# A change to a kernel

A Trainium2 kernel in raw Bass. Each change is traced through the code before it is run; then its result is given, and at the end why.

## The inputs

From the reference program:

~~~python
kernel_name = 'mk_conv_attn_hybrid_d4_conv_nhwc768_r4_2fae20'
~~~

The reference program's inputs, by name, type and shape:

~~~text
x: float32 [4, 16, 16, 192]
L0_conv_in_proj_w: float32 [192, 192]
L0_conv_conv_w: float32 [96, 1, 3, 3]
L0_conv_conv_b: float32 [96]
L0_conv_x_proj_w: float32 [4, 44, 96]
L0_conv_dt_projs_w: float32 [4, 96, 12]
L0_conv_dt_projs_b: float32 [4, 96]
L0_conv_A_logs: float32 [384, 16]
L0_conv_Ds: float32 [384]
L0_conv_out_norm_g: float32 [96]
L0_conv_out_norm_b: float32 [96]
L0_conv_out_proj_w: float32 [192, 96]
L1_conv_w_qkv: float32 [192, 576]
L1_conv_w_out: float32 [192, 192]
L2_attn_w_qkv: float32 [576, 192]
L2_attn_b_qkv: float32 [576]
L2_attn_w_proj: float32 [192, 192]
L2_attn_b_proj: float32 [192]
L2_attn_w_fc1: float32 [768, 192]
L2_attn_b_fc1: float32 [768]
L2_attn_w_fc2: float32 [192, 768]
L2_attn_b_fc2: float32 [192]
L2_attn_g1: float32 [192]
L2_attn_beta1: float32 [192]
L2_attn_g2: float32 [192]
L2_attn_beta2: float32 [192]
L2_attn_scales: float32 [13]
L2_ffn_gate_w: float32 [16, 192]
L2_ffn_w1: float32 [16, 512, 192]
L2_ffn_w2: float32 [16, 192, 512]
L2_ffn_w3: float32 [16, 512, 192]
L2_ffn_sw1: float32 [1024, 192]
L2_ffn_sw2: float32 [192, 1024]
L2_ffn_sw3: float32 [1024, 192]
L3_attn_w_qkv: float32 [192, 576]
L3_attn_b_qkv: float32 [576]
L3_attn_w_out: float32 [192, 192]
L3_attn_b_out: float32 [192]
L3_ffn_Wr: float32 [8, 192]
L3_ffn_Wi: float32 [8, 768, 192]
L3_ffn_bi: float32 [8, 768]
L3_ffn_Wo: float32 [8, 192, 768]
L3_ffn_bo: float32 [8, 192]
~~~

## The kernel

This version passes the check below. Parts that the changes do not touch are left out, as marked.

~~~python
import concourse.bass as bass
from concourse import mybir
from contextlib import ExitStack
import math
F32 = mybir.dt.float32
BF16 = mybir.dt.bfloat16
F16 = mybir.dt.float16
I16 = mybir.dt.int16
I32 = mybir.dt.int32
U32 = mybir.dt.uint32
ALU = mybir.AluOpType
ACT = mybir.ActivationFunctionType
# ... lines 13 to 17 left out
T = NB * L
C = 192
P = 128
CH = C // 2
NT = T // P
# ... lines 23 to 28 left out
    def sb(self, name, shape, dt=F32):
        return self.stack.enter_context(self.nc.sbuf_tensor(name, shape, dt))
    def ps(self, name, shape, dt=F32):
# ... lines 32 to 60 left out
    def __init__(self, ctx, pre, buffers=None):
        s = lambda n: ctx.sem(f"{pre}_{n}")
        self.stats, self.gmean, self.spread, self.gvar = s("gn_stats"), s("gn_gmean"), s("gn_spread"), s("gn_gvar")
        self.var, self.std, self.scale, self.out = s("gn_var"), s("gn_std"), s("gn_scale"), s("gn_out")
        sb = lambda n, sh: (buffers or ctx).sb(f"{pre}_{n}", sh)
# ... lines 66 to 72 left out
    def vector(self, v, src, dst, ps, ready, order=range(2 * NB)):
# ... lines 74 to 98 left out
    def tensor(self, pe, group, ps, ready=None):
# ... lines 100 to 144 left out
NG = DI // CG
KD = 4
# ... lines 147 to 155 left out
def scan_layer(nc, const, X, D):
    with ExitStack() as stack:
        ctx = Ctx(nc, stack)
# ... lines 159 to 177 left out
        ps = ctx.ps("ps_l1", [P, 8, BANK])
        d_dram = nc.dram_tensor("scan_d", (KD, DI, T), F32, kind="Internal").ap()
        S = lambda n: ctx.sem(f"l1_{n}")
# ... lines 181 to 191 left out
        stored = [S(f"stored{k}") for k in range(KD)]
# ... lines 193 to 197 left out
        turned, stats, var, std, rstd, normed, back, gate, res_ps, res = (
            S("turned"), S("stats"), S("var"), S("std"), S("rstd"), S("normed"), S("back"), S("gate"), S("res_ps"), S("res"))
        STEPS = 2 * NG
# ... lines 201 to 215 left out
        before = inner.sb("before_f", [P, P])
# ... lines 217 to 225 left out
        with nc.Block() as block:
            @block.sync
            def _(sp_):
                for h in range(2):
                    sp_.dma_start(xT[:, h, :], D["xT"][:, h, :]).then_inc(loaded_xT[h], 16)
                sp_.dma_start(group[:, :], D["group"]).then_inc(loaded_g, 16)
                for dst, src in ((w_in, "w_in"), (cw, "cw"), (cb, "cb"), (const["ident"], "ident"), (Dk, "Dk"), (gamma, "out_g"),
                                 (beta, "out_b")):
                    sp_.dma_start(dst[:], D[src]).then_inc(loaded_w, 16)
                for dst, src in ((wdt, "wdt"), (dtw, "dtw"), (dtb, "dtb"), (Alog, "Alog")):
                    sp_.dma_start(dst[:], D[src]).then_inc(loaded_p, 16)
                sp_.dma_start(qw["sc"][:], D["q_scales"].partition_broadcast(P)).then_inc(q_loaded, 16)
                for dst, src in ((wB, "wB"), (wC, "wC"), (before, "before"), (sel, "sel"), (selT, "selT"), (w_out, "w_out0")):
# ... lines 239 to 249 stand in the diff
                pool.memset(pad[:], 0.0).then_inc(cleared, 1)
                pool.memset(const["all"][:, :], 1.0).then_inc(constants, 1)
# ... lines 252 to 254 left out
            def _(v):
# ... lines 256 to 259 left out
                v.tensor_copy(const["identb"][:, :], const["ident"][:, :]).then_inc(constants, 1)
                v.tensor_copy(const["identh"][:, :], const["ident"][:, :]).then_inc(constants, 1)
# ... lines 262 to 278 left out
                v.tensor_copy(const["before"][:, :], before[:, :]).then_inc(constants, 1)
            @block.scalar
            def _(act):
                gn.scalar(act)
                act.wait_ge(loaded_w, 112)
                for n in range(PTAPS):
                    at = TAPS - PTAPS + n
                    act.activation(diag[:, n, :], const["ident"][0:DI, 0:DI], ACT.Copy, scale=cw[:, at:at + 1]).then_inc(diagonal, 1)
# ... lines 287 to 358 left out
        with nc.Block() as block:
            @block.sync
            def _(sync):
                def store(i):
                    sync.wait_ge(d_ready, i + 1)
                    sync.dma_start(d_dram[ORDER[i]], dd[:, i, :]).then_inc(stored[i], 16)
# ... lines 365 to 468 left out
            def _(act):
# ... lines 470 to 494 left out
                def integer(w, i):
# ... lines 496 to 503 left out
                    act.activation(qw[q_weights[w][1]][:, :] if i == 3 else src, src, ACT.Identity if i in (0, 3) else ACT.Relu,
                                   scale=qw["rc"][0:parts, unit:unit + 1] if i == 0 else (1.0 if i == 1 else -1.0),
# ... lines 506 to 613 left out
HE = 16
# ... lines 615 to 618 left out
PAIR = 6 * HE
NG3 = NH // HG
VPAD = 3 * 32
def neighbour_layer(nc, K, X, D):
    with ExitStack() as stack:
        ctx = Ctx(nc, stack)
# ... lines 625 to 648 left out
        ps = ctx.ps("ps_l2", [P, 8, BANK])
        S = lambda n: ctx.sem(f"l2_{n}")
# ... lines 651 to 656 left out
        o_sb, bc, inverse, normed, o_proj, added = S("o_sb"), S("bc"), S("inverse"), S("normed"), S("o_proj"), S("added")
        v_hi, p_act, p_vec, p_low = S("v_hi"), S("p_act"), S("p_vec"), S("p_low")
        lift = ctx.sb("n_lift", [P, 1])
        QS = HE ** -0.5
        ORDER = (0, 2, 1, 3)
        UNITS = 3 * NH // 2
        HEADS = NB * NH
# ... lines 664 to 667 left out
        with nc.Block() as block:
# ... lines 669 to 770 left out
            def _(act):
# ... lines 772 to 775 left out
                def take_high(i):
                    half, o = i // 4, ORDER[i % 4]
                    act.wait_ge(proj, i + 1)
                    act.activation(hi[:, o, half * BANK:(half + 1) * BANK], ps[0:CH, i if i < 4 else 2 + i % 2, :], ACT.Copy,
                                   scale=QS if o < 2 else 1.0).then_inc(high, 1)
# ... lines 781 to 983 left out
def quantised_layer(nc, K, X, D):
    with ExitStack() as stack:
        ctx = Ctx(nc, stack)
        sc, rc, wqk, wv, wp, w1, w2 = (K["q"][n] for n in ("sc", "rc", "wqk", "wv", "wp", "w1", "w2"))
        U = ctx.sb("q_U", [P, NT, C])
# ... lines 989 to 1031 left out
        ps = ctx.ps("ps_l3", [P, 8, BANK])
        S = lambda n: ctx.sem(f"l3_{n}")
# ... lines 1034 to 1038 left out
        taken, late_part, minus, unit = S("taken"), S("late_part"), S("minus"), S("unit")
# ... lines 1040 to 1042 left out
        prob, turned, turned_sb, summed, o_sb = S("prob"), S("turned"), S("turned_sb"), S("summed"), S("o_sb")
# ... lines 1044 to 1049 left out
        HEADS = NB * NH
        GROUP = NH // 2
        LAG = 10
        STEPS = HEADS + LAG + 2
# ... lines 1054 to 1056 left out
        TURN = LAG + NH + 3
# ... lines 1058 to 1061 left out
        with nc.Block() as block:
# ... lines 1063 to 1068 left out
            def _(pool):
# ... lines 1070 to 1111 left out
                for h in range(HEADS):
# ... lines 1113 to 1129 left out
                    if h >= TURN + 4 and h < TURN + 4 + 2 * NH and (h - TURN - 4) % NH < 3:
                        b, part = divmod(h - TURN - 4, NH)
# ... lines 1132 to 1380 left out
            def _(act):
# ... lines 1382 to 1400 left out
                def shift(h):
# ... lines 1402 to 1404 left out
                    act.activation(lt[:, h % 2, :, :].rearrange("p q k -> p (q k)"), ps[:, h % 2, :], ACT.Identity,
                                   scale=kf[:, K_ATTN:K_ATTN + 1], bias=kf[:, K_CENTRE:K_CENTRE + 1]).then_inc(shifted, 1)
# ... lines 1407 to 1655 left out
class Turned:
    def __init__(self, ctx):
        self.turned, self.copied = ctx.sem("uT_turned"), ctx.sem("uT_copied")
    def tensor(self, pe, use, ln, ln_use, U, ps, ident):
        for n in range(4):
            for t in range(4):
                ln.done(pe, ln_use, (n // 2) * 4 + t)
                mm = pe.transpose(ps[0:CH, n, t * P:(t + 1) * P], U[:, (n // 2) * 4 + t, (n % 2) * CH:(n % 2 + 1) * CH],
                                  ident[:, :])
            mm.then_inc(self.turned, 1)
    def scalar(self, act, use, uT, ps):
        for n in range(4):
            act.wait_ge(self.turned, 4 * use + n + 1)
# ... lines 1669 to 1671 left out
CA = P
CB = C - CA
XS = 16.0
WS = 256.0
BS = 2 * P
XW = 3 * P
# ... lines 1678 to 1683 stand in the diff
def expert_layer(nc, K, X, D, ln, pre, use, routed, tiles, gated, R, out=None):
    WU = 2 if gated else 1
    NU = WU * tiles * P
    ND = tiles * C
    PAIRS = tiles // 2
    BANKS = 4 // WU
    NR = NT * routed
    UNIT = 1 / (XS * WS)
    plan = []
    sets = 0
    if gated:
        plan += [Block("shared", q, 0) for q in range(4)]
        sets = 1
    FIRST = len(plan)
    ROUTED = routed + OVER
    plan += [Block("routed", n, sets + n) for n in range(ROUTED)]
    sets += ROUTED
    if gated:
        plan += [Block("shared", q, sets) for q in range(4)]
        sets += 1
    STEPS = len(plan)
# ... lines 1705 to 1709 left out
    begins = [min(b for b in range(STEPS) if plan[b].wset == w) for w in range(sets)]
    ends = [max(b for b in range(STEPS) if plan[b].wset == w) for w in range(sets)]
    NST = 4
    DIRECT = 2 if gated else 3
    EARLY = (FIRST + DIRECT) * PAIRS
# ... lines 1715 to 1721 stand in the diff
        ga = ctx.sb(f"{pre}_ga", [CA, 2, routed], F16)
        gb = ctx.sb(f"{pre}_gb", [2 * CB, 2, routed], F16)
        iota = ctx.sb(f"{pre}_iota", [P, routed])
        first = ctx.sb(f"{pre}_first", [P, routed])
        slots1 = ctx.sb(f"{pre}_slots1", [P, BS], F16)
        seat = ctx.sb(f"{pre}_seat", [P, NT, routed])
        hot = ctx.sb(f"{pre}_hot", [P, 2, NT, BS], F16)
# ... lines 1729 to 1731 left out
        besti = ctx.sb(f"{pre}_besti", [P, NT, 8], U32)
# ... lines 1733 to 1744 left out
        slot = ctx.sb(f"{pre}_slot", [P, 2 * NT], U32)
# ... lines 1746 to 1748 left out
        st_a = [ctx.sb(f"{pre}_sta{a}", [CA, NU]) for a in range(NST)]
        st_b = [ctx.sb(f"{pre}_stb{a}", [2 * CB, NU]) for a in range(NST)]
        st_d = [ctx.sb(f"{pre}_std{a}", [P, ND]) for a in range(NST)]
        wa_hi = [ctx.sb(f"{pre}_wa_hi{a}", [CA, NU], F16) for a in range(2)]
        wa_lo = [ctx.sb(f"{pre}_wa_lo{a}", [CA, NU], F16) for a in range(2)]
        wb_hi = [ctx.sb(f"{pre}_wb_hi{a}", [2 * CB, NU], F16) for a in range(2)]
        wb_lo = [ctx.sb(f"{pre}_wb_lo{a}", [2 * CB, NU], F16) for a in range(2)]
# ... lines 1756 to 1768 stand in the diff
        ps = ctx.ps(f"ps_{pre}", [P, 8, BANK])
        half_bank = lambda n: ps[:, n, 0:PARTS_X * P].bitcast(F16)
        S = lambda n: ctx.sem(f"{pre}_{n}")
# ... lines 1772 to 1779 stand in the diff
        scattered = [S(f"scattered{a}") for a in range(2)]
        comb_turned, comb_sb, bias_ps, bias_added = S("comb_turned"), S("comb_sb"), S("bias_ps"), S("bias_added")
        hi_ab, hi_d, lo_ab, lo_d = S("hi_ab"), S("hi_d"), S("lo_ab"), S("lo_d")
        early_high = S("early_high")
        turned, turned_sb, up, activated, h_full, h_high, h_done, down, taken, added = (
            S("turned"), S("turned_sb"), S("up"), S("activated"), S("h_full"), S("h_high"), S("h_done"), S("down"),
            S("taken"), S("added"))
        gathered = [S(f"gathered{t}") for t in range(NT)]
# ... lines 1788 to 1792 left out
        shared_before = lambda b: sum(p.kind == "shared" for p in plan[:b])
        routed_before = lambda b: sum(p.kind == "routed" for p in plan[:b])
        with nc.Block() as block:
            @block.sync
            def _(sync):
                def load(w):
                    a = w % NST
                    if w >= NST:
                        sync.wait_ge(lo_ab, 2 * (w - NST + 1))
                        sync.wait_ge(lo_d, w - NST + 1)
                    expert, late = source(w)
                    if late is None:
                        rows = lambda n: slice(expert * n, (expert + 1) * n)
                    else:
                        if late == 0:
                            sync.wait_ge(placed, 2)
                        pick_up = sync.value_load(who[0:1, late:late + 1], min_val=0, max_val=routed - 1)
                        rows = lambda n: ds(pick_up * n, n)
                    sync.dma_start(st_a[a][:, :], D[f"{pre}_ua"][rows(CA), :]).then_inc(w_in[a], 16)
                    for half in range(2):
                        sync.dma_start(st_b[a][half * CB:(half + 1) * CB, :], D[f"{pre}_ub"][rows(CB), :]).then_inc(w_in[a], 16)
                    sync.dma_start(st_d[a][:, :], D[f"{pre}_dn"][rows(P), :]).then_inc(w_in[a], 16)
                    if not gated:
                        if w >= 4:
                            sync.wait_ge(activated, tiles * (w - 3))
                        sync.dma_start(bias[:, w % 4, :], D[f"{pre}_b"][rows(P), :]).then_inc(b_in[w % 4], 16)
                def load_rows(n):
# ... lines 1820 to 1833 stand in the diff
                    sync.dma_start(bo[:, :], D[f"{pre}_bo"]).then_inc(loaded, 16)
# ... lines 1835 to 1840 stand in the diff
                    while ahead < sets and begins[ahead - NST] <= b - 1:
                        load(ahead)
# ... lines 1843 to 1853 stand in the diff
                        sync.dma_start(out[t * P:(t + 1) * P, :], X[:, t, :]).then_inc(out_done, 16)
                    sync.wait_ge(out_done, 16 * NT)
            @block.gpsimd
            def _(pool):
                def high(k):
                    b, q = divmod(k, PAIRS)
# ... lines 1860 to 1865 left out
                    src = h32[:, k % 3, :] if gated else act_out[:, k % 3, :]
                    pool.tensor_copy(h_hi[:, b % 2, q, :], src).then_inc(h_high, 1)
# ... lines 1868 to 1874 stand in the diff
                    if n >= 2:
# ... lines 1876 to 1903 stand in the diff
                ln.vector(v, use, X, U, 1e-5)
# ... lines 1905 to 1913 stand in the diff
                for q in (1, 3):
                    v.wait_ge(dense_turned, q + 1)
                    v.tensor_copy(xd[:, q, :, :].rearrange("p a t -> p (a t)"), half_bank(q)).then_inc(dense_sb, 1)
                def split_up(w):
                    a = w % 2
                    v.wait_ge(hi_ab, 2 * w + 1)
                    v.scalar_tensor_tensor(wa_lo[a][:, :], st_a[w % NST][:, :], WS, wa_hi[a][:, :], ALU.mult, ALU.subtract).then_inc(lo_ab, 1)
                    v.wait_ge(hi_ab, 2 * w + 2)
                    v.scalar_tensor_tensor(wb_lo[a][:, :], st_b[w % NST][:, :], WS, wb_hi[a][:, :], ALU.mult, ALU.subtract).then_inc(lo_ab, 1)
                def split_down(w):
                    a = w % 2
                    v.wait_ge(hi_d, w + 1)
                    v.scalar_tensor_tensor(wd_lo[a][:, :], st_d[w % NST][:, :], WS, wd_hi[a][:, :], ALU.mult, ALU.subtract).then_inc(lo_d, 1)
# ... lines 1927 to 1932 left out
                def low(k):
# ... lines 1934 to 1939 left out
                    v.tensor_tensor(h_lo[:, b % 2, q, :], src, h_hi[:, b % 2, q, :], ALU.subtract).then_inc(h_done, 1)
                def take_shared(b):
                    q = plan[b].arg
# ... lines 1943 to 1948 left out
                def combine(q):
                    v.wait_ge(added, shared_before(STEPS) - NT // 2 + 1 + q)
# ... lines 1951 to 1962 stand in the diff
                if gated:
                    step(v.tensor_reduce(mx[:, :], lp, AX.X, ALU.max))
                    step(v.tensor_tensor(lg[:], lp, spread(mx[:, :]), ALU.subtract))
# ... lines 1966 to 1997 left out
                def one_hot(n):
                    if n >= 2:
                        v.wait_ge(turned, n - 1)
# ... lines 2001 to 2053 left out
                if plan[STEPS - 1].kind == "shared":
                    take_shared(STEPS - 1)
                    v.wait_ge(added, shared_before(STEPS))
# ... lines 2057 to 2071 left out
            def _(act):
                def split_up(w):
                    a = w % 2
                    act.wait_ge(w_in[w % NST], 16 * WD * (w // NST + 1))
                    if w >= 2:
                        act.wait_ge(up, PAIRS * (ends[w - 2] + 1))
                    act.activation(wa_hi[a][:, :], st_a[w % NST][:, :], ACT.Copy, scale=WS).then_inc(hi_ab, 1)
                    act.activation(wb_hi[a][:, :], st_b[w % NST][:, :], ACT.Copy, scale=WS).then_inc(hi_ab, 1)
                def split_down(w):
# ... lines 2081 to 2084 left out
                    act.activation(wd_hi[a][:, :], st_d[w % NST][:, :], ACT.Copy, scale=WS).then_inc(hi_d, 1)
                ln.scalar(act, use)
                act.wait_ge(loaded, LOADS)
                act.activation(ga[:, 0, :], ga_f[:, :], ACT.Copy, scale=WS).then_inc(gate_hi, 1)
                act.activation(gb[:, 0, :], gb_f[:, :], ACT.Copy, scale=WS).then_inc(gate_hi, 1)
# ... lines 2090 to 2097 stand in the diff
                split_up(0)
                if gated:
                    act.wait_ge(route, 2)
                    act.activation(lg[:], lg[:], ACT.Exp, scale=UNIT).then_inc(route_act, 1)
# ... lines 2102 to 2104 left out
                def turn_rows(b):
                    n = plan[b].arg
                    act.wait_ge(turned, n + 1)
                    if b >= 2:
                        act.wait_ge(up, PAIRS * (b - 1))
                    if n < DIRECT:
                        act.activation(xt[n % 2][:, 0:2, :].rearrange("p a t -> p (a t)"), ps[:, 4, :], ACT.Copy)
                        act.activation(xt[n % 2][:, 2, :], ps[:, 5, 0:BS], ACT.Copy).then_inc(turned_sb, 1)
                        return
                    act.activation(xt[n % 2][:, :, :].rearrange("p a t -> p (a t)"), half_bank(4 + n % 2), ACT.Copy).then_inc(turned_sb, 1)
# ... lines 2115 to 2123 stand in the diff
                for b in range(STEPS):
                    w = plan[b].wset
                    if ends[w] == b and w + 1 < sets:
                        split_up(w + 1)
                    for q in range(PAIRS):
                        k = b * PAIRS + q
# ... lines 2130 to 2132 left out
                        if gated:
                            act.activation(act_out[:, k % 3, :], ps[:, 2 * (k % 2), :], ACT.Silu, scale=UNIT).then_inc(activated, 1)
                        else:
                            act.wait_ge(b_in[w % 4], 16 * (w // 4 + 1))
                            for i in range(2):
                                act.activation(act_out[:, k % 3, i * BS:(i + 1) * BS], ps[:, k % 4, i * BS:(i + 1) * BS], ACT.Gelu, scale=UNIT,
# ... lines 2139 to 2150 left out
                    if b + 1 < STEPS and plan[b + 1].kind == "routed":
                        turn_rows(b + 1)
                    if b >= 1 and plan[b - 1].kind == "routed":
                        take(b - 1)
                if plan[STEPS - 1].kind == "routed":
                    take(STEPS - 1)
            @block.tensor
            def _(pe):
                keep_busy(pe, K, ps[:, 7, :], 15)
                for q in range(4):
                    pe.wait_ge(row_lo, 2 * (q // 2 + 1))
                    pe.wait_ge(row_hi, 2 * (q // 2 + 1))
# ... lines 2163 to 2169 stand in the diff
                for t in range(NT):
                    out = ps[:, 6, t * routed:(t + 1) * routed]
                    rows = lambda part: xd[:, t // 2, part, (t % 2) * P:(t % 2 + 1) * P]
# ... lines 2173 to 2179 left out
                def turn(b):
                    n = plan[b].arg
                    if n < DIRECT:
                        pe.wait_ge(hot_ready, NT * (n + 1))
                        pe.wait_ge(turned_sb, n)
# ... lines 2185 to 2194 stand in the diff
                        pe.wait_ge(turned_sb, n - 1)
# ... lines 2196 to 2202 stand in the diff
                    a = w % 2
                    if begins[w] == b:
                        pe.wait_ge(lo_ab, 2 * w + 2)
                    if plan[b].kind == "routed":
                        pe.wait_ge(turned_sb, plan[b].arg + 1)
                        x = xt[plan[b].arg % 2]
                    else:
                        x = xd[:, plan[b].arg, :, :]
                    for q in range(PAIRS):
                        k = b * PAIRS + q
# ... lines 2213 to 2226 left out
                def down_block(b):
# ... lines 2228 to 2230 left out
                    pe.wait_ge(h_done, (b + 1) * PAIRS)
                    if b >= 2:
                        if plan[b - 2].kind == "routed":
                            pe.wait_ge(taken, plan[b - 2].arg + 1)
# ... lines 2235 to 2270 left out
                if not gated:
                    pe.wait_ge(picked, 2)
                    pe.wait_ge(activated, 2 * STEPS * PAIRS)
                    pe.wait_ge(turned_sb, ROUTED)
# ... lines 2275 to 2287 left out
GU = GT * P
GD = GT * C
# ... lines 2290 to 2296 stand in the diff
class LastWeights:
    def __init__(self, ctx):
# ... lines 2299 to 2315 left out
    def load(self, sync, D, w):
        if w >= 5:
            sync.wait_ge(self.lo_done, {5: 3, 6: 6, 7: 18}[w])
        a, b, d = self.raw(w)
        sync.dma_start(a, D["g_ua"][w * CA:(w + 1) * CA, :]).then_inc(self.w_in[w], 16)
        for half in range(2):
            sync.dma_start(b[half * CB:(half + 1) * CB, :], D["g_ub"][w * CB:(w + 1) * CB, :]).then_inc(self.w_in[w], 16)
        sync.dma_start(d, D["g_dn"][w * P:(w + 1) * P, :]).then_inc(self.w_in[w], 16)
# ... lines 2324 to 2327 left out
    def high(self, act, n):
# ... lines 2329 to 2333 left out
        act.activation(hi, src, ACT.Copy, scale=WS).then_inc(self.hi_done, 1)
# ... lines 2335 to 2338 left out
def last_layer(nc, K, X, D, ln, use, R, out):
# ... lines 2340 to 2342 left out
    with ExitStack() as stack:
        ctx = Ctx(nc, stack)
        front = ctx.sb("g_front", [P, 2 * NT * C])
        U = front[:, 0:NT * C].rearrange("p (t c) -> p t c", c=C)
        xd = front[:, NT * C:2 * NT * C].bitcast(F16).rearrange("p (q a t) -> p q a t", q=4, a=PARTS_X)
        got = front[:, :].rearrange("p (t j c) -> p t j c", t=NT, j=2)
        U16 = ctx.sb("g_U16", [P, 2, NT, GX], F16)
        row_of = ctx.sb("g_row_of", [P, G_DIRECT, 2], F16)
# ... lines 2351 to 2358 left out
        hot = ctx.sb("g_hot", [P, G_DIRECT, NT, P], F16)
# ... lines 2360 to 2374 left out
        slot = ctx.sb("g_slot", [P, 2 * NT], U32)
# ... lines 2376 to 2381 left out
        xg = [ctx.sb(f"g_xg{a}", [P, XW + 2], F16) for a in range(G_X)]
# ... lines 2383 to 2386 left out
        o_sb = ctx.sb("g_o", [P, G_O, C])
# ... lines 2388 to 2390 left out
        ps = ctx.ps("ps_g", [P, 8, BANK])
        half_bank = lambda n: ps[:, n, 0:PARTS_X * P].bitcast(F16)
        S = lambda n: ctx.sem(f"g_{n}")
        loaded, gate_hi, gate_sb = S("loaded"), S("gate_hi"), S("gate_sb")
        x_in = [S(f"x_in{a}") for a in range(G_X)]
        d_in = [S(f"d_in{a}") for a in range(3)]
        sent = [S(f"sent{a}") for a in range(G_O)]
        named, second, direct_rows = S("named"), S("second"), S("direct_rows")
        row_hi, row_lo, dense_turned, dense_sb = S("row_hi"), S("row_lo"), S("dense_turned"), S("dense_sb")
        logits, route, route_act, top = S("logits"), S("route"), S("route_act"), S("top")
        picked, ranked, placed = S("picked"), S("ranked"), S("placed")
        scattered = [S(f"scattered{a}") for a in range(2)]
        comb_turned, comb_sb, bias_ps, bias_added = S("comb_turned"), S("comb_sb"), S("bias_ps"), S("bias_added")
        hot_ready, up_copied, early_high = S("hot_ready"), S("up_copied"), S("early_high")
        turned, turned_sb, up, activated, h_high, h_done, down, taken = (
            S("turned"), S("turned_sb"), S("up"), S("activated"), S("h_high"), S("h_done"), S("down"), S("taken"))
        gathered = [S(f"gathered{t}") for t in range(NT)]
        combined, out_done = S("combined"), S("out_done")
        counts = ps[:, 6, NR:NR + GE]
        with nc.Block() as block:
            @block.sync
            def _(sync):
# ... lines 2413 to 2423 left out
                def load_down(d):
                    if d == 0:
                        sync.wait_ge(placed, 2)
                        sync.wait_ge(R.lo_done, 3 * GE)
# ... lines 2428 to 2434 left out
                for j in range(2):
                    sync.dma_start(U16[:, j, :, XW:GX], D["g_rows"][:, j, :, :]).then_inc(named, 16)
# ... lines 2437 to 2442 left out
                for a in range(G_O):
                    sync.wait_ge(sent[a], 16 * ((G_BLOCKS + G_O - 1 - a) // G_O))
                for t in range(NT):
                    sync.dma_start(got[:, t, :, :], K["scratch_o"][2 * t * P:2 * (t + 1) * P, :].rearrange("(p j) c -> p j c", j=2)
                                   ).then_inc(gathered[t], 16)
# ... lines 2448 to 2452 left out
            def _(pool):
                def scatter(n):
                    j, t = divmod(n, NT)
                    if n >= 2:
                        pool.wait_ge(scattered[n % 2], 16 * (n // 2))
                    pool.indirect_dma_start(out=K["scratch_g"][:, :],
                                            out_offset=bass.IndirectOffsetOnAxis(ap=slot[:, n:n + 1], axis=0),
                                            in_=U16[:, j, t, :], in_offset=None).then_inc(scattered[n % 2], 16)
                def send(b):
                    pool.wait_ge(taken, b + 1)
                    if b == 0:
                        pool.wait_ge(direct_rows, 16)
                    row = row_of[:, b, :] if b < G_DIRECT else xg[b % G_X][:, XW:XW + 2]
# ... lines 2466 to 2472 stand in the diff
                pool.wait_ge(second, 1)
                pool.wait_ge(named, 32)
                for n in range(2 * NT):
                    scatter(n)
                gone = 0
                for k in range(EARLY, 2 * G_BLOCKS):
# ... lines 2479 to 2483 left out
                    while g == 1 and gone < min(b, (3 * (b - G_DIRECT) + 4) // 2):
                        send(gone)
                        gone += 1
                send(G_BLOCKS - 1)
            @block.vector
            def _(v):
                step = Chain(v, route)
                ln.vector(v, use, X, U, 1e-5)
                for n in range(2):
                    at = slice(n * NT // 2, (n + 1) * NT // 2)
                    v.wait_ge(row_hi, 2 * n + 1)
                    v.scalar_tensor_tensor(U16[:, 0, at, CA:2 * CA], U[:, at, 0:CA], XS, U16[:, 0, at, 0:CA], ALU.mult, ALU.subtract).then_inc(row_lo, 1)
                    v.wait_ge(row_hi, 2 * n + 2)
                    v.scalar_tensor_tensor(U16[:, 0, at, C + CA:2 * C], U[:, at, CA:C], XS, U16[:, 0, at, 2 * CA:C + CA], ALU.mult, ALU.subtract).then_inc(row_lo, 1)
                v.wait_ge(gate_hi, 2)
                v.scalar_tensor_tensor(ga[:, 1, :], ga_f[:, :], WS, ga[:, 0, :], ALU.mult, ALU.subtract).then_inc(gate_sb, 1)
                v.scalar_tensor_tensor(gb[:, 1, :], gb_f[:, :], WS, gb[:, 0, :], ALU.mult, ALU.subtract).then_inc(gate_sb, 1)
# ... lines 2501 to 2503 left out
                def low(k):
# ... lines 2505 to 2509 left out
                    v.tensor_tensor(h_lo[:, b % 2, g, :], act_out[:, k % 3, :], h_hi[:, b % 2, g, :], ALU.subtract).then_inc(h_done, 1)
# ... lines 2511 to 2772 left out
def attention_layer(nc, K, X, D, ln, tr, use, R):
    with ExitStack() as stack:
        ctx = Ctx(nc, stack)
        U = ctx.sb("a_U", [P, NT, C])
# ... lines 2777 to 2791 left out
        ps = ctx.ps("ps_l5", [P, 8, BANK])
        S = lambda n: ctx.sem(f"l5_{n}")
        loaded, biased, proj, evac, vals, v_sb = S("loaded"), S("biased"), S("proj"), S("evac"), S("vals"), S("v_sb")
        scores, peak, expd, norm, normed, turned, turned_sb, out_ps, out_sb, res_ps, res = (
            S("scores"), S("peak"), S("expd"), S("norm"), S("normed"), S("turned"), S("turned_sb"), S("out_ps"), S("out_sb"),
            S("res_ps"), S("res"))
        with nc.Block() as block:
# ... lines 2799 to 2852 left out
            def _(act):
# ... lines 2854 to 2860 left out
                for o in range(4):
                    for half in range(NHALF):
                        n = 2 * o + half
                        act.wait_ge(proj, n + 1)
                        act.activation(qk[:, o, half * BANK:(half + 1) * BANK], ps[0:CH, n % 4, :], ACT.Identity,
                                       scale=C ** -0.5 if o < 2 else 1.0, bias=bqk[:, o:o + 1]).then_inc(evac, 1)
# ... lines 2867 to 2889 left out
            def _(pe):
# ... lines 2891 to 2911 left out
                for n in range(NB + 3):
# ... lines 2913 to 2921 left out
                    if 1 <= n <= NB:
# ... lines 2923 to 2930 left out
                        mm.then_inc(turned, 1)
# ... lines 2932 to 2953 left out
def program(nc, D, out):
    with ExitStack() as stack:
        ctx = Ctx(nc, stack)
# ... lines 2957 to 2964 stand in the diff
                   "wqk": ctx.sb("q_wqk", [CH, 2 * 6 * P], BF16), "wv": ctx.sb("q_wv", [CH, 2 * C], BF16),
                   "wp": ctx.sb("q_wp", [CH, 2 * C]), "w1": ctx.sb("q_w1", [CH, 2 * FF], BF16),
                   "w2": ctx.sb("q_w2", [P, FT * C], BF16), "quantised": ctx.sem("q_quantised")},
             "scratch_clear": ctx.sem("scratch_clear"), "zero": ctx.sb("zero", [P, XW], F16)}
# ... lines 2969 to 2975 left out
        R = LastWeights(ctx)
        if LAYERS > 3:
            expert_layer(nc, K, X, D, ln, "m", 0, 16, 4, True, R)
# ... lines 2979 to 2985 left out
def _layouts(i):
# ... lines 2987 to 3015 left out
    row = np.arange(PAIR)
    head, part, e = row // (3 * HE), row // HE % 3, row % HE
    picks = []
    for at in range(3):
# ... lines 3020 to 3022 left out
    for at in range(3):
# ... lines 3024 to 3028 left out
    slot = np.arange(P)
# ... lines 3030 to 3074 left out
    o["iota"] = con(np.tile(np.arange(16, dtype=np.float32), (P, 1)))
    ch = np.arange(CH)
    p = np.arange(P)
    f = lambda a: con(a.astype(np.float32))
    o["group"] = f((ch[:, None] // 6 == ch[None, :] // 6) / np.float32(6))
    o["selT"] = f((ch[:, None, None] == CG * np.arange(NG)[None, :, None] + p[None, None, :] % CG).transpose(2, 1, 0))
    o["sel"] = f(ch[:, None, None] == CG * np.arange(NG)[None, :, None] + p[None, None, :] % CG)
    o["ident"] = f(np.eye(P))
    o["before"] = f(p[:, None] < p[None, :])
    o["slots1"] = con(np.tile(np.arange(1, BS + 1, dtype=np.float16), (P, 1)))
    o["g_first"] = con(np.tile(P * np.arange(GE, dtype=np.float32), (P, 1)))
# ... lines 3086 to 3092 stand in the diff
    near = (np.arange(HW)[None, :] >= start[:, None]) & (np.arange(HW)[None, :] < start[:, None] + HK)
    i, j = np.divmod(np.arange(T) % L, HW)
    one = np.arange(HW)
# ... lines 3096 to 3098 left out
def kernel(**inputs):
# ... lines 3100 to 3104 left out
    D = {n: nc.dram_tensor(f"in_{n}", a.shape, mybir.dt.from_np(a.dtype), kind="ExternalInput").ap()
# ... lines 3106 to 3110 left out
~~~

## The check

Each version is built for the chip and then run in the instruction-level simulator with its race detector on. The run must end, and the outputs must be finite and agree with the reference within bounds. A version can fail by a data race, a semaphore race, a deadlock, NaN or inf, wrong values, a read of memory that it has not written, or a refusal by the build. The simulator fills memory that was never written with NaN and refuses most reads of bytes that still belong to an earlier tile.

## Change 1, to the kernel above

~~~diff
--- before.py
+++ after.py
@@ -239,11 +239,12 @@
                     sp_.dma_start(dst[:], D[src]).then_inc(loaded_s, 16)
                 sp_.dma_start(X[:, :, :], D["x"].rearrange("(t p) c -> p t c", p=P)).then_inc(loaded_s, 16)
                 sp_.wait_ge(zeroed, 1)
-                sp_.dma_start(const["scratch_x"].rearrange("(p n) c -> p n c", p=P),
+                sp_.dma_start(const["scratch_x"][:, 0:XW].rearrange("(p n) c -> p n c", p=P),
                               const["zero"][:, :].unsqueeze(1).broadcast_to([P, SLOTS // P, XW])).then_inc(const["scratch_clear"], 16)
                 sp_.dma_start(const["scratch_g"][:, 0:XW].rearrange("(p n) c -> p n c", p=P),
                               const["zero"][:, :].unsqueeze(1).broadcast_to([P, G_BLOCKS, XW])).then_inc(const["scratch_clear"], 16)
-                sp_.dma_start(const["scratch_g"][:, XW:XW + 4], D["g_spare"]).then_inc(const["scratch_clear"], 16)
+                sp_.dma_start(const["scratch_g"][:, XW:XW + 4], D["g_spare"][0:G_BLOCKS * P, :]).then_inc(const["scratch_clear"], 16)
+                sp_.dma_start(const["scratch_x"][:, XW:XW + 4], D["g_spare"]).then_inc(const["scratch_clear"], 16)
             @block.gpsimd
             def _(pool):
                 pool.memset(const["zero"][:, :], 0.0).then_inc(zeroed, 1)
@@ -1678,6 +1679,9 @@
 PARTS_X = 3
 OVER = (2 * T - 2) // BS
 SLOTS = (16 + OVER) * BS
+M_X = 5
+M_O = 4
+GX = XW + 32
 class Block:
     def __init__(self, kind, arg, wset):
         self.kind, self.arg, self.wset = kind, arg, wset
@@ -1715,7 +1719,8 @@
     with ExitStack() as stack:
         ctx = Ctx(nc, stack)
         U = ctx.sb(f"{pre}_U", [P, NT, C])
-        U16 = ctx.sb(f"{pre}_U16", [P, NT, XW], F16)
+        U16 = ctx.sb(f"{pre}_U16", [P, 2, NT, GX], F16)
+        row_of = ctx.sb(f"{pre}_row_of", [P, 2, DIRECT, 2], F16)
         xd = ctx.sb(f"{pre}_xd", [P, 4, PARTS_X, BS], F16)
         ga_f = ctx.sb(f"{pre}_ga_f", [CA, routed])
         gb_f = ctx.sb(f"{pre}_gb_f", [2 * CB, routed])
@@ -1756,13 +1761,13 @@
         wd_hi = [ctx.sb(f"{pre}_wd_hi{a}", [P, ND], F16) for a in range(2)]
         wd_lo = [ctx.sb(f"{pre}_wd_lo{a}", [P, ND], F16) for a in range(2)]
         bias = ctx.sb(f"{pre}_bias", [P, 4, tiles])
-        xg = [ctx.sb(f"{pre}_xg{a}", [P, 2, XW], F16) for a in range(3)]
+        xg = [ctx.sb(f"{pre}_xg{a}", [P, 2, XW + 2], F16) for a in range(M_X)]
         xt = [ctx.sb(f"{pre}_xt{a}", [P, PARTS_X, BS], F16) for a in range(2)]
         act_out = ctx.sb(f"{pre}_act", [P, 3, BANK])
         h32 = ctx.sb(f"{pre}_h32", [P, 3, BANK])
         h_hi = ctx.sb(f"{pre}_h_hi", [P, 2, PAIRS, BANK], F16)
         h_lo = ctx.sb(f"{pre}_h_lo", [P, 2, PAIRS, BANK], F16)
-        o_sb = ctx.sb(f"{pre}_o", [P, 2, 2, C])
+        o_sb = ctx.sb(f"{pre}_o", [P, M_O, 2, C])
         got = ctx.sb(f"{pre}_got", [P, NT, 2, C])
         bo = ctx.sb(f"{pre}_bo", [routed, C])
         combT = ctx.sb(f"{pre}_combT", [routed, T])
@@ -1772,8 +1777,9 @@
         loaded, gate_hi, gate_sb = S("loaded"), S("gate_hi"), S("gate_sb")
         w_in = [S(f"w_in{a}") for a in range(NST)]
         b_in = [S(f"b_in{a}") for a in range(4)]
-        x_in = [S(f"x_in{a}") for a in range(3)]
-        stored = [S(f"stored{a}") for a in range(2)]
+        x_in = [S(f"x_in{a}") for a in range(M_X)]
+        sent = [S(f"sent{a}") for a in range(M_O)]
+        named, second, direct_rows = S("named"), S("second"), S("direct_rows")
         row_hi, row_lo, dense_turned, dense_sb = S("row_hi"), S("row_lo"), S("dense_turned"), S("dense_sb")
         logits, route, route_act, top = S("logits"), S("route"), S("route_act"), S("top")
         picked, ranked, placed = S("picked"), S("ranked"), S("placed")
@@ -1820,14 +1826,15 @@
                     if n == DIRECT:
                         for a in range(2):
                             sync.wait_ge(scattered[a], 16 * NT)
-                    if n >= DIRECT + 3:
-                        sync.wait_ge(turned, n - 2)
-                    sync.dma_start(xg[n % 3][:, :, :], K["scratch_x"][n * BS:(n + 1) * BS, :].rearrange("(i p) c -> p i c", p=P)
-                                   ).then_inc(x_in[n % 3], 16)
-                def store(n):
-                    sync.wait_ge(taken, n + 1)
-                    sync.dma_start(K["scratch_y"][n * BS:(n + 1) * BS, :].rearrange("(i p) c -> p i c", p=P),
-                                   o_sb[:, n % 2, :, :]).then_inc(stored[n % 2], 16)
+                    if n >= DIRECT + M_X:
+                        sync.wait_ge(turned, n - M_X + 1)
+                        sync.wait_ge(sent[(n - M_X) % M_O], 32 * ((n - M_X) // M_O + 1))
+                    sync.dma_start(xg[n % M_X][:, :, :], K["scratch_x"][n * BS:(n + 1) * BS, 0:XW + 2].rearrange("(i p) c -> p i c", p=P)
+                                   ).then_inc(x_in[n % M_X], 16)
+                    if n == DIRECT:
+                        for i in range(2):
+                            sync.dma_start(row_of[:, i, :, :], K["scratch_x"][0:DIRECT * BS, XW:XW + 2].rearrange(
+                                "(d i p) c -> i p d c", i=2, p=P)[i]).then_inc(direct_rows, 16)
                 for dst, src in ((ga_f, f"{pre}_ga"), (gb_f, f"{pre}_gb"), (iota, "iota"), (first, "first")):
                     sync.dma_start(dst[:], D[src][:, 0:dst.shape[1]]).then_inc(loaded, 16)
                 if not gated:
@@ -1835,6 +1842,8 @@
                 sync.dma_start(slots1[:, :], D["slots1"]).then_inc(loaded, 16)
                 for w in range(NST):
                     load(w)
+                for j in range(2):
+                    sync.dma_start(U16[:, j, :, XW:GX], D["g_rows"][:, j, :, :]).then_inc(named, 16)
                 clear_last(sync, K)
                 ahead = NST
                 for b in range(-2, STEPS + 2):
@@ -1843,11 +1852,14 @@
                         ahead += 1
                     if 0 <= b + 2 < STEPS and plan[b + 2].kind == "routed" and plan[b + 2].arg >= DIRECT:
                         load_rows(plan[b + 2].arg)
-                    if 0 <= b - 2 < STEPS and plan[b - 2].kind == "routed":
-                        store(plan[b - 2].arg)
-                        if plan[b - 2].arg == ROUTED - 1:
-                            for n in range(2):
-                                R.load(sync, D, n)
+                    if 0 <= b - 2 < STEPS and plan[b - 2].kind == "routed" and plan[b - 2].arg == ROUTED - 1:
+                        for a in range(M_O):
+                            sync.wait_ge(sent[a], 32 * ((ROUTED + M_O - 1 - a) // M_O))
+                        for t in range(NT):
+                            sync.dma_start(got[:, t, :, :], K["scratch_y"][2 * t * P:2 * (t + 1) * P, :].rearrange("(p j) c -> p j c", j=2)
+                                           ).then_inc(gathered[t], 16)
+                        for n in range(2):
+                            R.load(sync, D, n)
                 if out is not None:
                     for t in range(NT):
                         sync.wait_ge(combined, min(2 * t + 3, 2 * NT))
@@ -1868,7 +1880,7 @@
                 def scatter(n):
                     j, t = divmod(n, NT)
                     if n == 0:
-                        pool.wait_ge(K["scratch_clear"], 48)
+                        pool.wait_ge(K["scratch_clear"], 64)
                         pool.wait_ge(row_lo, 4)
                         pool.wait_ge(row_hi, 4)
                         pool.wait_ge(placed, 1)
@@ -1876,28 +1888,26 @@
                         pool.wait_ge(scattered[n % 2], 16 * (n // 2))
                     pool.indirect_dma_start(out=K["scratch_x"][:, :],
                                             out_offset=bass.IndirectOffsetOnAxis(ap=slot[:, n:n + 1], axis=0),
-                                            in_=U16[:, t, :], in_offset=None).then_inc(scattered[n % 2], 16)
-                def gather(t, j):
-                    if t == 0 and j == 0:
-                        for n in range(2):
-                            pool.wait_ge(stored[n], 16 * ((ROUTED + 1 - n) // 2))
-                    pool.indirect_dma_start(out=got[:, t, j, :], out_offset=None, in_=K["scratch_y"][:, :],
-                                            in_offset=bass.IndirectOffsetOnAxis(ap=slot[:, j * NT + t:j * NT + t + 1], axis=0)
-                                            ).then_inc(gathered[t], 16)
-                BACK = {STEPS * PAIRS - 5: 1, STEPS * PAIRS - 4: 3, STEPS * PAIRS - 3: 5, STEPS * PAIRS - 2: 8, STEPS * PAIRS - 1: 11}
-                moved = 0
-                back = 0
+                                            in_=U16[:, j, t, :], in_offset=None).then_inc(scattered[n % 2], 16)
+                def send(n):
+                    pool.wait_ge(taken, n + 1)
+                    if n == 0:
+                        pool.wait_ge(direct_rows, 32)
+                    for i in range(2):
+                        row = row_of[:, i, n, :] if n < DIRECT else xg[n % M_X][:, i, XW:XW + 2]
+                        pool.indirect_dma_start(out=K["scratch_y"][:, :],
+                                                out_offset=bass.IndirectOffsetOnAxis(ap=row.bitcast(U32), axis=0),
+                                                in_=o_sb[:, n % M_O, i, :], in_offset=None).then_inc(sent[n % M_O], 16)
+                pool.wait_ge(second, 1)
+                pool.wait_ge(named, 32)
+                for n in range(2 * NT):
+                    scatter(n)
+                gone = 0
                 for k in range(EARLY, STEPS * PAIRS):
-                    while moved < 2 * NT:
-                        scatter(moved)
-                        moved += 1
-                    while back < BACK.get(k, 0):
-                        gather(back // 2, back % 2)
-                        back += 1
                     high(k)
-                while back < 2 * NT:
-                    gather(back // 2, back % 2)
-                    back += 1
+                    while k % PAIRS == PAIRS - 1 and gone < routed_before(k // PAIRS):
+                        send(gone)
+                        gone += 1
             @block.vector
             def _(v):
                 step = Chain(v, route)
@@ -1905,9 +1915,9 @@
                 for n in range(2):
                     at = slice(n * NT // 2, (n + 1) * NT // 2)
                     v.wait_ge(row_hi, 2 * n + 1)
-                    v.scalar_tensor_tensor(U16[:, at, CA:2 * CA], U[:, at, 0:CA], XS, U16[:, at, 0:CA], ALU.mult, ALU.subtract).then_inc(row_lo, 1)
+                    v.scalar_tensor_tensor(U16[:, 0, at, CA:2 * CA], U[:, at, 0:CA], XS, U16[:, 0, at, 0:CA], ALU.mult, ALU.subtract).then_inc(row_lo, 1)
                     v.wait_ge(row_hi, 2 * n + 2)
-                    v.scalar_tensor_tensor(U16[:, at, C + CA:2 * C], U[:, at, CA:C], XS, U16[:, at, 2 * CA:C + CA], ALU.mult, ALU.subtract).then_inc(row_lo, 1)
+                    v.scalar_tensor_tensor(U16[:, 0, at, C + CA:2 * C], U[:, at, CA:C], XS, U16[:, 0, at, 2 * CA:C + CA], ALU.mult, ALU.subtract).then_inc(row_lo, 1)
                 v.wait_ge(gate_hi, 2)
                 v.scalar_tensor_tensor(ga[:, 1, :], ga_f[:, :], WS, ga[:, 0, :], ALU.mult, ALU.subtract).then_inc(gate_sb, 1)
                 v.scalar_tensor_tensor(gb[:, 1, :], gb_f[:, :], WS, gb[:, 0, :], ALU.mult, ALU.subtract).then_inc(gate_sb, 1)
@@ -1951,12 +1961,13 @@
                     for j in range(2):
                         for t in (2 * q, 2 * q + 1):
                             if j == 0:
-                                v.wait_ge(gathered[t], 32)
+                                v.wait_ge(gathered[t], 16)
                             else:
                                 v.wait_ge(combined, 4 * q + 1 + t % 2)
                             v.scalar_tensor_tensor(X[:, t, :], got[:, t, j, :], wts[:, t, j:j + 1], X[:, t, :], ALU.mult, ALU.add
                                                    ).then_inc(combined, 1)
                 split_up(0)
+                v.tensor_copy(U16[:, 1, :, 0:XW], U16[:, 0, :, 0:XW]).then_inc(second, 1)
                 v.wait_ge(logits, 1)
                 lp = ps[:, 6, 0:NR].rearrange("p (t e) -> p t e", t=NT)
                 spread = lambda a: a.unsqueeze(2).broadcast_to([P, NT, routed])
@@ -2090,8 +2101,8 @@
                 for n in range(2):
                     at = slice(n * NT // 2, (n + 1) * NT // 2)
                     ln.done(act, use, (n + 1) * NT // 2 - 1)
-                    act.activation(U16[:, at, 0:CA], U[:, at, 0:CA], ACT.Copy, scale=XS).then_inc(row_hi, 1)
-                    act.activation(U16[:, at, 2 * CA:C + CA], U[:, at, CA:C], ACT.Copy, scale=XS).then_inc(row_hi, 1)
+                    act.activation(U16[:, 0, at, 0:CA], U[:, at, 0:CA], ACT.Copy, scale=XS).then_inc(row_hi, 1)
+                    act.activation(U16[:, 0, at, 2 * CA:C + CA], U[:, at, CA:C], ACT.Copy, scale=XS).then_inc(row_hi, 1)
                 for q in (0, 2):
                     act.wait_ge(dense_turned, q + 1)
                     act.activation(xd[:, q, :, :].rearrange("p a t -> p (a t)"), half_bank(q), ACT.Copy).then_inc(dense_sb, 1)
@@ -2115,9 +2126,9 @@
                 def take(b):
                     n = plan[b].arg
                     act.wait_ge(down, b + 1)
-                    if n >= 2:
-                        act.wait_ge(stored[n % 2], 16 * (n // 2))
-                    act.activation(o_sb[:, n % 2, :, :], ps[:, 6 + b % 2, :].rearrange("p (i c) -> p i c", i=2)[:, :, 0:C], ACT.Copy,
+                    if n >= M_O:
+                        act.wait_ge(sent[n % M_O], 32 * (n // M_O))
+                    act.activation(o_sb[:, n % M_O, :, :], ps[:, 6 + b % 2, :].rearrange("p (i c) -> p i c", i=2)[:, :, 0:C], ACT.Copy,
                                    scale=1 / WS).then_inc(taken, 1)
                 if plan[0].kind == "routed":
                     turn_rows(0)
@@ -2163,7 +2174,7 @@
                     for part in range(PARTS_X):
                         for i in range(2):
                             mm = pe.transpose(half_bank(q)[:, part * BS + i * P:part * BS + (i + 1) * P],
-                                              U16[:, 2 * q + i, part * P:(part + 1) * P], K["identh"][:, :])
+                                              U16[:, 0, 2 * q + i, part * P:(part + 1) * P], K["identh"][:, :])
                     mm.then_inc(dense_turned, 1)
                 pe.wait_ge(dense_sb, 4)
                 pe.wait_ge(gate_sb, 2)
@@ -2185,10 +2196,10 @@
                         for part in range(PARTS_X):
                             out = ps[:, 4 + part // 2, (part % 2) * BS:(part % 2 + 1) * BS]
                             for t in range(NT):
-                                mm = pe.matmul(out, U16[:, t, part * P:(part + 1) * P], hot[:, n % 2, t, :], start=(t == 0), stop=(t == NT - 1))
+                                mm = pe.matmul(out, U16[:, 0, t, part * P:(part + 1) * P], hot[:, n % 2, t, :], start=(t == 0), stop=(t == NT - 1))
                         mm.then_inc(turned, 1)
                         return
-                    pe.wait_ge(x_in[n % 3], 16 * ((n - DIRECT) // 3 + 1))
+                    pe.wait_ge(x_in[n % M_X], 16 * ((n - DIRECT) // M_X + 1))
                     if n == DIRECT:
                         pe.wait_ge(turned_sb, n)
                     elif n >= 2:
@@ -2196,7 +2207,7 @@
                     for part in range(PARTS_X):
                         for i in range(2):
                             mm = pe.transpose(half_bank(4 + n % 2)[:, part * BS + i * P:part * BS + (i + 1) * P],
-                                              xg[n % 3][:, i, part * P:(part + 1) * P], K["identh"][:, :])
+                                              xg[n % M_X][:, i, part * P:(part + 1) * P], K["identh"][:, :])
                     mm.then_inc(turned, 1)
                 def up_block(b):
                     w = plan[b].wset
@@ -2290,7 +2301,6 @@
 G_OVER = (2 * T - 2) // P
 G_BLOCKS = GE + G_OVER
 G_DIRECT = 6
-GX = XW + 32
 G_O = 7
 G_X = 8
 G_TRIO = 3 * P
@@ -2466,7 +2476,7 @@
                     pool.indirect_dma_start(out=K["scratch_o"][:, :],
                                             out_offset=bass.IndirectOffsetOnAxis(ap=row.bitcast(U32), axis=0),
                                             in_=o_sb[:, b % G_O, :], in_offset=None).then_inc(sent[b % G_O], 16)
-                pool.wait_ge(K["scratch_clear"], 48)
+                pool.wait_ge(K["scratch_clear"], 64)
                 pool.wait_ge(row_lo, 4)
                 pool.wait_ge(row_hi, 4)
                 pool.wait_ge(placed, 1)
@@ -2957,8 +2967,8 @@
         X = ctx.sb("X", [P, NT, C])
         K = {"ident": ctx.sb("ident", [P, P]), "identb": ctx.sb("identb", [P, P], BF16), "identh": ctx.sb("identh", [P, P], F16),
              "before": ctx.sb("before", [P, P], BF16), "all": ctx.sb("all", [P, P], BF16),
-             "scratch_x": nc.dram_tensor("scratch_x", (SLOTS, XW), F16, kind="Internal").ap(),
-             "scratch_y": nc.dram_tensor("scratch_y", (SLOTS, C), F32, kind="Internal").ap(),
+             "scratch_x": nc.dram_tensor("scratch_x", (SLOTS, GX), F16, kind="Internal").ap(),
+             "scratch_y": nc.dram_tensor("scratch_y", (2 * T + SLOTS, C), F32, kind="Internal").ap(),
              "scratch_g": nc.dram_tensor("scratch_g", (G_BLOCKS * P, GX), F16, kind="Internal").ap(),
              "scratch_o": nc.dram_tensor("scratch_o", (2 * T + G_BLOCKS * P, C), F32, kind="Internal").ap(),
              "q": {"sc": ctx.sb("q_sc", [P, 13]), "rc": ctx.sb("q_rc", [P, 13]), "steps": ctx.sb("q_steps", [P, 4]),
@@ -3086,7 +3096,7 @@
     row = 2 * (P * np.arange(NT, dtype=np.uint32)[None, :] + p.astype(np.uint32)[:, None])
     row = np.stack([row, row + 1], axis=1)[..., None]
     o["g_rows"] = con(np.concatenate([row, np.zeros((P, 2, NT, (GX - XW) // 2 - 1), np.uint32)], axis=3)).view(np.float16)
-    row = 2 * T + np.arange(G_BLOCKS * P, dtype=np.uint32)
+    row = 2 * T + np.arange(SLOTS, dtype=np.uint32)
     o["g_spare"] = con(np.stack([row, np.zeros_like(row)], axis=1)).view(np.float16)
     o["first"] = con(np.tile(BS * np.arange(16, dtype=np.float32), (P, 1)))
     start = np.clip(np.arange(HW) - HK // 2, 0, HW - HK)
~~~

### Trace

1. The diff, hunk by hunk.
 - Layer 1 sync: clears only columns 0:XW of `scratch_x`, slices `g_spare` for `scratch_g`, and adds a fourth `scratch_clear` increment that writes `g_spare` into `scratch_x[:, XW:XW+4]`.
 - Constants: `M_X`=5, `M_O`=4, and `GX`=416 moved up.
 - SBUF: `U16` becomes [P,2,NT,GX], `row_of` is new, `xg` has 5 buffers of [P,2,XW+2], `o_sb` has 4 slots.
 - Semaphores: `x_in` has 5, `stored` is replaced by `sent` (4), and `named`, `second`, `direct_rows` are new.
 - Sync: row loads are recycled by 5 and also wait on `sent`; `row_of` and `g_rows` loads are new; `store` is gone; plain loads fill `got`.
 - Pool: gathers go, `send` scatters come, and `scratch_clear` is awaited at 64.
 - Vector: indices of `U16`, `gathered` at 16, a new copy for j=1.
 - Act: `U16` indices, `take` waits on `sent`. PE: `U16` and `xg` indices.
 - Last layer and `program`: wait of 64, and wider `scratch_x` and longer `scratch_y`. Layout: `g_spare` gets SLOTS rows.

2. Numbers. `U16[:, 2 * q + i, ...]` over q<4 gives NT=8, so T=1024. BS=256, OVER=2046//256=7, SLOTS=23*256=5888. Gated: FIRST=4, ROUTED=23, STEPS=31, PAIRS=2, DIRECT=2, EARLY=12. Blocks 4..26 are routed 0..22.

3. Clearing. `SLOTS // P`=46, so "(p n) c" gives [128,46,384], matching the broadcast. `g_spare` is stacked u32 [5888,2], viewed as f16 [5888,4], which fits `scratch_x[:, XW:XW+4]`; the slice `[0:G_BLOCKS * P]` serves `scratch_g`. Four increments of 16 make 64, and both printed pool waits say 64. The two destinations in `scratch_x` are disjoint columns.

4. Who writes `U16[:, 1, :, 0:XW]`, and is its source complete? `v.tensor_copy(U16[:, 1, :, 0:XW], U16[:, 0, :, 0:XW])` reads what vector itself wrote with `row_lo`, with no `row_lo` wait on vector. The Trainium skill's Vector engine page warns that the pipeline drain does not make a same-engine read after write safe. Is there a semaphore path? `for q in (1, 3): v.wait_ge(dense_turned, q + 1)` reaches 4. The PE transposes for q=3 stand behind `pe.wait_ge(row_lo, 2 * (q // 2 + 1))`=4 and `row_hi` 4. So `dense_turned`=4 implies that all eight tiles are complete, and the copy comes after it. That path orders the copy.

5. Columns XW:GX of both halves come from `D["g_rows"][:, j, :, :]`, [P,8,32] f16, two DMAs into `named`; pool waits 32 and `second` 1 before `scatter(0)`. `in_=U16[:, j, t, :]` is 416 wide, equal to a `scratch_x` row. All bytes sent are written.
 The four loads before `named` are sets 0..3 with w < NST, so no recycling wait stands before them; `source` is left out, but `late` indexes overflow experts. `second` follows vector's `split_up(0)`, which needs only Act's split of weights 0. No dependence on pool appears there.

6. Row ids. `row` is 2*(128*t+p)+j; the loaded view "(p j) c -> p j c" of rows 256t..256t+255 puts row 256t+2p+j in `got[p,t,j]`. It agrees. Spare rows hold 2048+slot, at most 7935, inside `scratch_y` of 7936 rows. Real ids are each carried by one slot, so destinations are distinct within and between scatters.

7. `row_of`: "(d i p) c -> i p d c" gives rows d*256+i*128+p, shape [128,2,2], into `row_of[:, i, :, :]`. It follows the `scattered` waits of 16*8 each (16 scatters alternate between two semaphores). Two increments give 32, which `send(0)` awaits. For `xg[n % M_X][:, i, XW:XW + 2]`, i=1 begins at byte 772+768=1540, a multiple of 4, so the U32 bitcast is aligned. The SBUF page's element-alignment rule holds.

8. `xg` recycling. n=2: `x_in[2]` at 16. n=6: `x_in[1]` at 16. n=7: `x_in[2]` at 32, loaded after `turned` >= 3 (blocks 0,1,2 turned) and `sent[2]` >= 32 (send 2 landed). n=22: `turned` >= 18, `sent[17%4=1]` >= 32*5; block 17 is the fifth on `sent[1]` (1,5,9,13,17). PE and pool readers are both closed. Pool's read after the load is ordered through `x_in`, `turned`, `turned_sb`, `up`, `down`, `taken`.

9. `o_sb`. Take n=4 awaits `sent[0]` >= 32; n=22 awaits `sent[2]` >= 160, blocks 2,6,10,14,18. Each send gives 32 by two scatters. Can a later send fill an earlier count? Send n+4 needs `taken` n+5, and that take waits for block n's full 32. The DMA page's warning about shared semaphores is met, since every wait asks for the full sum of what has been issued.

10. Deadlock? Pool at k=13 (b=6) sends 0 and 1; send 1 needs Act's `take(5)` in iteration 6, after `turn_rows(7)`, which needs load n=3, without a `sent` wait. At block b pool sends n=b-5, needing Act iteration b; that iteration needs no `high` of block b+1. Load n waits for send n-5, issued at pool block n (n >= 7), while its rows are used for block n+4. Take n occurs at iteration n+5 and wants send n-4, issued at block n+1. Every edge points backwards. At k=55 (b=27), `routed_before`=23, so send 22 goes out.

11. Final loads. `sent` waits: (26,25,24,23)//4 = 6,6,6,5 blocks, and 23 in total. They are issued at sync b=28; the last weight set 24 loads once begins[20]=23 <= b-1, at b=24, so nothing needed is stuck behind. One DMA per tile gives `gathered[t]`=16, as awaited. `combine` needs the closing shared blocks only, so no ring through pool forms. The wait of the removed `gather` on `stored` is replaced by these.

12. Space. `U16` +7168, `row_of` +16, `xg` +3112, `o_sb` +3072: about 13.4 KB per partition. The printed expert tensors come to about 160 KB and the printed outer ones near 19 KB with guessed widths. `LastWeights` is left out, so the total cannot be formed; this remains a risk, not a finding.

13. Legality: the new vector copy is SBUF f16 to SBUF f16; indirect DMAs stay on pool; plain loads are on sync. `take` reads PSUM as before with two free dims into `o_sb[:, n % M_O]`. PE operands keep 128 contiguous columns.

14. Weighing: no fault appears in the printed lines. The riskiest new access is vector's copy of its own `U16` half, closed by `v.wait_ge(dense_turned, q + 1)` at 4 through PE's `row_lo` wait. Unseen space is the chief doubt. The forecast is that the version passes.

Verdict before the run: it passes the check (chance of passing: 80 in 100).

### Result

The version passed the check. It also gave the right result on a Trainium2 chip.

## Why change 1 passed

A near version deadlocked:

~~~text
DeadlockException: Deadlock detected!
simulate(): machine quiescent with 8 timeline(s) still parked — deadlock:
  Core 0: ACT waits for PL, PL waits for ACT.
  Core 0: ACT is stuck at I-8966 (Activation, kernel.py:2130): m_sent0 (Sem126) is 0 and must be >= 32. PL I-7876 (DMACopy, kernel.py:1898) would add 16, but comes 1 instruction after I-7875, where PL is stuck; 9 more instructions would add to it.
  Core 0: PL is stuck at I-7875 (RegisterMove, just before kernel.py:1898): m_taken (Sem197) is 4 and must be >= 5. ACT I-8966 (Activation, kernel.py:2130) would add 1, but ACT is stuck at it; 18 more instructions would add to it.
[cut]
~~~

From that version to this one:

~~~diff
--- before.py
+++ after.py
@@ -1903,9 +1903,10 @@
                 for n in range(2 * NT):
                     scatter(n)
+                gone = 0
                 for k in range(EARLY, STEPS * PAIRS):
                     high(k)
-                    if k % PAIRS == PAIRS - 1:
-                        for n in range(routed_before(k // PAIRS - 1), routed_before(k // PAIRS)):
-                            send(n)
+                    while k % PAIRS == PAIRS - 1 and gone < routed_before(k // PAIRS):
+                        send(gone)
+                        gone += 1
             @block.vector
             def _(v):
~~~

The place most easily broken is the first trip of the Pool loop. It starts at `EARLY` = (4+2)*2 = 12, block 6, while two routed blocks already precede block 6. The counter closes the gap: `gone` starts at 0 and `gone < routed_before(k // PAIRS)` is `gone < 2` at k=13, so sends 0 and 1 both go out. After that one send follows per block, up to send 22 at block 27.

The near version sent `range(routed_before(k // PAIRS - 1), routed_before(k // PAIRS))`. At block 6 that is range(1, 2): only send 1. Send 0 belonged to block 5, which the loop never visits. Act's fifth take (n=4) waits `sent[0]` for 32 before reusing slot 0, and Pool's send 4 waits `taken` for 5.

The message fits exactly: `m_sent0` is 0, `m_taken` is 4, and 1+9=10 remaining adders are sends 4, 8, 12, 16 and 20, two scatters each. Send 0 has none. The deciding rule comes from the code: a wait needs its increments to be issued.

The copy into `U16[:, 1, ...]` is held by `dense_turned` reaching 4, which PE reaches only after `row_lo` and `row_hi` are 4.

The trace in hindsight. Step 10 decided it: "Pool at k=13 (b=6) sends 0 and 1" is the line the near version lacked.

Two false statements. Step 10: "send n-4, issued at block n+1"; for n=4 that gives block 5, which the loop skips. Send 0 is issued at block 6, still before Act's take 4 in iteration 9. Step 11: "combine needs the closing shared blocks only"; it also waits `gathered[t]` for 16, whose loads follow the `sent` waits on Pool.

Step 6's one slot per real id and step 10's need for `high` rest partly on left-out lines. Step 12 guessed some widths and formed no total. The build and check settle space and deadlock there, and the chip run gave the right result.

To carry over. When per-block work is issued from a loop that starts late, run its first trip and check that items due in skipped blocks are still issued, above all where another engine waits on their semaphore to reuse a slot.
